# Four cross-attention layers with a state scan and a Gelu feed-forward

A Trainium2 kernel in Tile, and a series of changes to it. Each change is traced through the code, then its result is given.

The kernel takes 4 batches of 1024 tokens of width 256 through four cross-attention layers against 77 context tokens, with a state recurrence after the first layer and a Gelu feed-forward at the end. `stream0` runs the first layer on blocks of 256 tokens. `scan_round` iterates the recurrence over 64 chunks of 16 steps, with a conditional loop for the case where six rounds have not converged, and `stream` runs the rest. The tensor engine multiplies and transposes into the PSUM pools `psS` and `psM`; the vector, scalar and GpSimd engines do the softmax, norms and evacuation, and the sync queue issues the DMAs. Per-batch keys, values and folded matrices come from DRAM into the single-slot pool `bt`, while the `kB` tiles rotate. `drive` interleaves up to `width` generators, one stretch between yields per round, and data dependences and slot rotation order the engines.

## The inputs

The reference program's inputs, by name, type and shape:

~~~text
x: float32 [4, 1024, 256]
ctx_1024: float32 [4, 77, 256]
itok_BxS2_4_31999: int32 [4, 77]
ctxb_2048x64: float32 [4, 77, 64]
mask_1x1xSxS2_if1: int32 [1, 1, 1024, 77]
mask_BxSxS2_bk0: bool [4, 1024, 77]
L0_xattn_A: float32 [64, 64]
L0_xattn_Bmat: float32 [256, 64]
L0_xattn_Cmat: float32 [64, 256]
L0_xattn_W_in: float32 [256, 256]
L0_xattn_b_in: float32 [256]
L0_xattn_W_qkv: float32 [768, 256]
L0_xattn_b_qkv: float32 [768]
L0_xattn_W_o: float32 [256, 256]
L0_xattn_b_o: float32 [256]
L0_xattn_W_prog: float32 [256, 64]
L0_xattn_b_prog: float32 [256]
L0_xattn_g1: float32 [256]
L0_xattn_beta1: float32 [256]
L0_xattn_g2: float32 [256]
L0_xattn_beta2: float32 [256]
L1_xattn_ln_g: float32 [256]
L1_xattn_ln_b: float32 [256]
L1_xattn_wq: float32 [256, 1024]
L1_xattn_bq: float32 [1024]
L1_xattn_wkv: float32 [256, 2048]
L1_xattn_bkv: float32 [2048]
L1_xattn_wo: float32 [1024, 256]
L1_xattn_bo: float32 [256]
L2_xattn_Wq: float32 [256, 256]
L2_xattn_bq: float32 [256]
L2_xattn_Wk: float32 [256, 256]
L2_xattn_bk: float32 [256]
L2_xattn_Wv: float32 [256, 256]
L2_xattn_bv: float32 [256]
L2_xattn_Wo: float32 [256, 256]
L2_xattn_bo: float32 [256]
L2_xattn_ln_g: float32 [256]
L2_xattn_ln_b: float32 [256]
L3_xattn_qn_w: float32 [256]
L3_xattn_qn_b: float32 [256]
L3_xattn_cn_w: float32 [256]
L3_xattn_cn_b: float32 [256]
L3_xattn_n2_w: float32 [256]
L3_xattn_n2_b: float32 [256]
L3_xattn_q_w: float32 [256, 256]
L3_xattn_kv_w: float32 [256, 512]
L3_xattn_proj_w: float32 [256, 256]
L3_xattn_proj_b: float32 [256]
L3_xattn_fc1_w: float32 [256, 1024]
L3_xattn_fc1_b: float32 [1024]
L3_xattn_fc2_w: float32 [1024, 256]
L3_xattn_fc2_b: float32 [256]
~~~

## The kernel

This version passes the check below.

~~~python
from contextlib import ExitStack
import concourse.bass as bass
import concourse.tile as tile
from concourse import mybir
from concourse.masks import make_identity
from concourse._compat import with_exitstack
F32 = mybir.dt.float32
FR = mybir.dt.float32r
BF = mybir.dt.bfloat16
I32 = mybir.dt.int32
U8 = mybir.dt.uint8
AF = mybir.ActivationFunctionType
ALU = mybir.AluOpType
AX = mybir.AxisListType
PSUM = bass.MemoryType.PSUM
DRAM = bass.MemoryType.DRAM
NB, T, D, NK = 4, 1024, 256, 77
EPS = 1e-5
SL = 16
SC = T // SL
SW = (SC + 1) * 2
ROUNDS = 6
NEG = -3.38e38
NT = 2
TB = NT * 128
WA, LA, WB, LB = 6, 2, 4, 10
NX, NE = 6, 4
NCH = 5
ROWS = [128, 128, 128, 128, 104]
def pieces(lo, hi):
    return list(range(lo // 128, (hi - 1) // 128 + 1))
def rounds_of(groups):
    out = []
    for i in range(max(len(g) for g in groups)):
        for j, g in enumerate(groups):
            if i < len(g):
                out.append((j, g[i], i == 0, i == len(g) - 1))
    return out
@with_exitstack
def body(ctx: ExitStack, tc: tile.TileContext, w, out, stop_after=None):
    nc = tc.nc
    pe, dve, act, pool, sp = nc.tensor, nc.vector, nc.scalar, nc.gpsimd, nc.sync
    def mk(p, shape, dt=F32, name="t", **kw):
        if name in SMALL and id(p) in BUFS:
            kw["bufs"] = 8
        elif "bufs" not in kw and name in BUFS.get(id(p), {}):
            kw["bufs"] = BUFS[id(p)][name]
        return p.tile(shape, dt, name=name, tag=kw.pop("tag", name), **kw)
    BUFS = {}
    SMALL = ("lnst", "lnmv", "lnrs", "rs_v", "rs_t", "rs_i", "mx", "sm", "r")
    psS = ctx.enter_context(tc.tile_pool(name="psS", bufs=2, space=PSUM))
    psM = ctx.enter_context(tc.tile_pool(name="psM", bufs=4, space=PSUM))
    dr = ctx.enter_context(tc.tile_pool(name="dr", bufs=1, space=DRAM))
    cst = ctx.enter_context(tc.tile_pool(name="cst", bufs=1))
    rctx = ExitStack()
    scn = rctx.enter_context(tc.tile_pool(name="scn", bufs=1, side="right"))
    def bank():
        return psM.tile([128, 512], F32, name="pm", tag="pm")
    def tbank():
        return psM.tile([128, 512], F32, name="pm", tag="pm")
    def row(p, name):
        t = mk(p, [128, w[name].shape[0]], name="r_" + name)
        sp.dma_start(out=t, in_=w[name].partition_broadcast(128))
        return t
    def col(p, ap, n, name):
        t = mk(p, [128, n], name="c_" + name)
        sp.dma_start(out=t, in_=ap.rearrange("(c p) -> p c", p=128))
        return t
    def load_w(p, ap, name):
        c = ap.shape[0] // 128
        t = mk(p, [128, c, ap.shape[1]], name=name)
        sp.dma_start(out=t, in_=ap.rearrange("(c p) n -> p c n", p=128))
        return t
    def split(dst_hi, dst_lo, src):
        act.copy(dst_hi, src)
        dve.tensor_tensor(dst_lo, src, dst_hi, ALU.subtract)
    ident = mk(cst, [128, 128], name="ident")
    make_identity(nc, ident)
    identb = mk(cst, [128, 128], BF, name="identb")
    dve.tensor_copy(identb, ident)
    m8 = mk(cst, [128, 8], name="m8")
    dve.tensor_reduce(m8, ident.rearrange("p (h d) -> p h d", d=16), AX.X, ALU.add)
    m4 = mk(cst, [128, 4], name="m4")
    dve.tensor_reduce(m4, ident.rearrange("p (h d) -> p h d", d=32), AX.X, ALU.add)
    ones = mk(cst, [128, 128], name="ones")
    dve.memset(ones, 1.0)
    hm = mk(cst, [128, NCH, 8], name="hm")
    dve.memset(hm, 1.0)
    pool.affine_select(hm, hm, pattern=[[128, NCH], [-NK, 8]], base=0,
                       channel_multiplier=1, compare_op=ALU.is_ge, fill=0.0)
    pool.affine_select(hm, hm, pattern=[[-128, NCH], [NK, 8]], base=NK - 1,
                       channel_multiplier=-1, compare_op=ALU.is_ge, fill=0.0)
    causal = mk(cst, [128, NK], BF, name="causal")
    dve.memset(causal, 0.0)
    pool.affine_select(causal, causal, pattern=[[-1, NK]], base=0,
                       channel_multiplier=1, compare_op=ALU.is_ge, fill=NEG)
    def transpose_w(src, nchunk, dst, scale_col=None, k=1.0):
        for kc in range(2):
            for o in range(0, nchunk, 4):
                n = min(4, nchunk - o)
                ps = bank()
                for i in range(n):
                    pe.transpose(ps[:, i * 128:(i + 1) * 128],
                                 src[:, o + i, kc * 128:(kc + 1) * 128], ident)
                d = dst[:, kc, o * 128:(o + n) * 128]
                if scale_col is None and k == 1.0:
                    act.copy(d, ps[:, :n * 128])
                elif scale_col is None:
                    dve.tensor_scalar(d, ps[:, :n * 128], k, None, ALU.mult)
                else:
                    dve.tensor_scalar(d, ps[:, :n * 128], scale_col[:, kc:kc + 1], k,
                                      ALU.mult, ALU.mult)
    def col_times_w(wt, vec, n, out_t, k=1.0, add=None):
        ps = bank()
        for m in range(n):
            for kc in range(2):
                pe.matmul(ps[:, m:m + 1], lhsT=wt[:, kc, m * 128:(m + 1) * 128],
                          rhs=vec[:, kc:kc + 1], start=kc == 0, stop=kc == 1)
        if add is None:
            dve.tensor_scalar(out_t, ps[:, :n], k, None, ALU.mult)
        else:
            dve.tensor_tensor(out_t, ps[:, :n], add, ALU.add)
            if k != 1.0:
                dve.tensor_scalar(out_t, out_t, k, None, ALU.mult)
    def split_w(p, src, name):
        h = mk(p, list(src.shape), FR, name=name + "h")
        l = mk(p, list(src.shape), FR, name=name + "l")
        split(h, l, src)
        return h, l
    def mm3(o, a, b, start, stop):
        pe.matmul(o, lhsT=a[0], rhs=b[0], start=start, stop=False)
        pe.matmul(o, lhsT=a[0], rhs=b[1], start=False, stop=False)
        pe.matmul(o, lhsT=a[1], rhs=b[0], start=False, stop=stop)
    def rsqrt(p, y, var, n, rows):
        v = mk(p, [128, n], name="rs_v")[:rows]
        t = mk(p, [128, n], name="rs_t")[:rows]
        i = mk(p, [128, n], I32, name="rs_i")[:rows]
        dve.tensor_scalar(v, var, EPS, None, ALU.add)
        dve.tensor_scalar(i, v.bitcast(I32), 1, None, ALU.logical_shift_right)
        dve.tensor_scalar(y.bitcast(I32), i, -1.0, float(0x5F3759DF), ALU.mult, ALU.add)
        dve.tensor_scalar(v, v, -0.5, None, ALU.mult)
        for _ in range(3):
            dve.tensor_tensor(t, y, y, ALU.mult)
            dve.tensor_tensor(t, t, v, ALU.mult)
            dve.scalar_tensor_tensor(y, t, 1.5, y, ALU.add, ALU.mult)
    def ln_hat(p, src, n, rows=128, eng=None, name="xh"):
        st = mk(p, [128, n, 6], name="lnst")
        mv = mk(p, [128, n, 2], name="lnmv")
        rs = mk(p, [128, n], name="lnrs")
        xh = mk(p, [128, n, D], name=name)
        for i in range(n):
            dve.bn_stats(st[:rows, i], src[:rows, i])
            dve.bn_aggr(mv[:rows, i], st[:rows, i])
        rsqrt(p, rs[:rows], mv[:rows, :, 1], n, rows)
        for i in range(n):
            (eng or dve).tensor_scalar(xh[:rows, i], src[:rows, i], mv[:rows, i, 0:1],
                                       rs[:rows, i:i + 1], ALU.subtract, ALU.mult)
        return xh
    def to_T(xh):
        ps = bank()
        for kc in range(2):
            for i in range(NT):
                o = kc * TB + i * 128
                pe.transpose(ps[:, o:o + 128], xh[:, i, kc * 128:(kc + 1) * 128], ident)
        return ps.rearrange("p (c t) -> p c t", c=2)
    def to_T_split(p, xh, one=False):
        h = mk(p, [128, 2, TB], FR, name="xTh")
        l = mk(p, [128, 2, TB], FR, name="xTl")
        ps = to_T(xh)
        if one:
            act.activation(h, ps, AF.Identity, bias=ones[:, 0:1])
            dve.scalar_tensor_tensor(l, ps, 1.0, h, ALU.add, ALU.subtract)
        else:
            split(h, l, ps)
        return h, l
    def q_proj(p, wq, bq, xT):
        qh = mk(p, [128, 2, TB], FR, name="qTh")
        ql = mk(p, [128, 2, TB], FR, name="qTl")
        ps = bank().rearrange("p (m t) -> p m t", m=2)
        for m in range(2):
            sl = slice(m * 128, (m + 1) * 128)
            for kc in range(2):
                mm3(ps[:, m], (wq[0][:, kc, sl], wq[1][:, kc, sl]),
                    (xT[0][:, kc], xT[1][:, kc]), kc == 0, kc == 1)
        for m in range(2):
            act.activation(qh[:, m], ps[:, m], AF.Identity, bias=bq[:, m:m + 1])
            dve.scalar_tensor_tensor(ql[:, m], ps[:, m], bq[:, m:m + 1], qh[:, m], ALU.add, ALU.subtract)
        return qh, ql
    def stile():
        return psS.tile([128, 2, 512], F32, name="S", tag="S")
    def softmax_a(p, S, mult=None):
        sv = S[:, :, :308].rearrange("p j (h k) -> p j h k", k=NK)
        mx = mk(p, [128, 2, 4], name="mx")
        dve.tensor_reduce(mx, sv, AX.X, ALU.max)
        P = mk(p, [128, 8 * NK], name="P")
        pv = P.rearrange("p (j h k) -> p j h k", j=2, k=NK)
        dve.tensor_tensor(pv, sv, mx[:, :, :, None].broadcast_to([128, 2, 4, NK]), ALU.subtract)
        act.activation(P, P, AF.Exp)
        p8 = P.rearrange("p (h k) -> p h k", k=NK)
        if mult is not None:
            pool.tensor_tensor(p8, p8, mult[:, None, :].broadcast_to([128, 8, NK]), ALU.mult)
        return P
    def softmax_b(p, P, eps=None):
        p8 = P.rearrange("p (h k) -> p h k", k=NK)
        sm = mk(p, [128, 8], name="sm")
        dve.tensor_reduce(sm, p8, AX.X, ALU.add)
        if eps is not None:
            dve.tensor_scalar(sm, sm, eps, None, ALU.add)
        r = mk(p, [128, 8], name="r")
        dve.reciprocal(r, sm)
        pool.tensor_tensor(p8, p8, r[:, :, None].broadcast_to([128, 8, NK]), ALU.mult)
    def units(p, n, scores, done, eps=None, mult=None):
        P = {}
        for u in range(n + 2):
            if u >= 2:
                done(u - 2, P.pop(u - 2))
            if u < n:
                S = stile()
                scores(u, S)
                P[u] = softmax_a(p, S, mult(u) if mult else None)
            if 1 <= u <= n:
                softmax_b(p, P[u - 1], eps)
            if u < n + 1:
                yield
    def evac_T(eT, P, ti):
        for c0, n in ((0, 3), (3, 2)):
            tp = tbank()
            for c in range(c0, c0 + n):
                r = ROWS[c]
                pe.transpose(tp[:r, (c - c0) * 128:(c - c0) * 128 + 128], P[:, c * 128:c * 128 + r], ident)
            v = tp.rearrange("p (c t) -> p c t", t=128)
            if n == 3:
                act.copy(eT[:, c0:c0 + 3, ti * 128:(ti + 1) * 128], v[:, :3])
            else:
                act.copy(eT[:, 3, ti * 128:(ti + 1) * 128], v[:, 0])
                act.copy(eT[:104, 4, ti * 128:(ti + 1) * 128], v[:104, 1])
    def pv(ps, V, eT, off, groups):
        for g, c, st, en in rounds_of(groups):
            r = ROWS[c]
            o = off + g * 32
            pe.matmul(ps[32 * g:32 * g + 32, :], lhsT=V[:r, c, o:o + 32], rhs=eT[:r, c, :],
                      start=st, stop=en, tile_position=(0, 32 * g))
    def tokmm(ps, lhs, rhs, n):
        for t in range(NT):
            for c in range(n):
                pe.matmul(ps[:, t], lhsT=lhs(c, t), rhs=rhs(c), start=c == 0, stop=c == n - 1)
    def out_proj(oT, wo, xb, dst):
        ps = bank().rearrange("p (t d) -> p t d", d=D)
        tokmm(ps, lambda c, t: oT[:, c, t * 128:(t + 1) * 128], lambda c: wo[:, c], 2)
        dve.tensor_tensor(dst, ps, xb, ALU.add)
    def rowb(r):
        return r[:, None, :].broadcast_to([128, NT, D])
    def add_row(p, src, r, name="xb"):
        t = mk(p, [128, NT, D], name=name)
        pool.tensor_tensor(t, src, rowb(r), ALU.add)
        return t
    def toks(ap, b, i):
        return ap[b, i * TB:(i + 1) * TB].rearrange("(i p) d -> p i d", p=128)
    def drive(gens, width, lag):
        gens, live, n = list(gens), [], 0
        while gens or live:
            if gens and len(live) < width and n >= lag:
                live.append(gens.pop(0))
                n = 0
            n += 1
            for g in list(live):
                if next(g, 1) is not None:
                    live.remove(g)
            if not live:
                n = lag
    xcr = mk(scn, [128, 2, NB, NK], name="xcr")
    xch = mk(scn, [128, 2, NB, NK], name="xch")
    with tc.tile_pool(name="ctxp", bufs=2, side="right") as cp:
        for b in range(NB):
            ct = mk(cp, [128, 1, D], name="ct")
            sp.dma_start(out=ct[:NK, 0], in_=w["ctx_1024"][b])
            ch = ln_hat(cp, ct, 1, rows=NK, name="ch")
            ps = bank()
            for i, s in enumerate((ct, ch)):
                for kc in range(2):
                    o = (2 * i + kc) * 128
                    pe.transpose(ps[:, o:o + NK], s[:NK, 0, kc * 128:(kc + 1) * 128], ident[:NK, :NK])
            v = ps.rearrange("p (i c k) -> p i c k", i=2, k=128)
            act.copy(xcr[:, :, b], v[:, 0, :, :NK])
            dve.tensor_copy(xch[:, :, b], v[:, 1, :, :NK])
    def ctx_affine(p, g, b_):
        t = mk(p, [128, 2, NB, NK], name="cn")
        for kc in range(2):
            dve.tensor_scalar(t[:, kc], xch[:, kc], g[:, kc:kc + 1], b_[:, kc:kc + 1], ALU.mult, ALU.add)
        return t
    def k_blockdiag(p, cn, wk, bk, nh, mask, emit):
        pss = []
        for m in range(2):
            ps = bank()
            for kc in range(2):
                pe.matmul(ps[:, :NB * NK], lhsT=wk[:, kc, m * 128:(m + 1) * 128],
                          rhs=cn[:, kc].rearrange("p b k -> p (b k)"), start=kc == 0, stop=kc == 1)
            pss.append(ps)
        for b in range(NB):
            kf = mk(p, [128, 2, nh, NK], name="kf")
            for m in range(2):
                src = pss[m][:, b * NK:(b + 1) * NK][:, None, :].broadcast_to([128, nh, NK])
                mb = mask[:, :, None].broadcast_to([128, nh, NK])
                if bk is None:
                    dve.tensor_tensor(kf[:, m], src, mb, ALU.mult)
                else:
                    dve.scalar_tensor_tensor(kf[:, m], src, bk[:, m:m + 1], mb, ALU.add, ALU.mult)
            emit(b, kf.rearrange("p m h k -> p m (h k)"))
    def v_packed(p, cn, wv, voff, brow, dh, emit):
        nh = D // dh
        for b in range(NB):
            per = mk(p, [128, 2, 3, NK], name="per")
            pool.tensor_copy(per, cn[:, :, b][:, :, None, :].broadcast_to([128, 2, 3, NK]))
            pf = per.rearrange("p c r k -> p c (r k)")
            vp = mk(p, [128, NCH, D], name="vp")
            for c in range(NCH):
                o = (128 * c) % NK
                ps = bank()
                for kc in range(2):
                    pe.matmul(ps[:, :D], lhsT=pf[:, kc, o:o + 128], rhs=wv[:, kc, voff:voff + D],
                              start=kc == 0, stop=kc == 1)
                src = ps[:, :D]
                if brow is not None:
                    dve.tensor_tensor(vp[:, c], src, brow, ALU.add)
                    src = vp[:, c]
                g = nh // 8
                dve.tensor_tensor(vp[:, c].rearrange("p (g h d) -> p g h d", g=g, h=8),
                                  src.rearrange("p (g h d) -> p g h d", g=g, h=8),
                                  hm[:, c][:, None, :, None].broadcast_to([128, g, 8, dh]), ALU.mult)
            emit(b, vp)
    x1m_d = dr.tile([NB, T, D], F32, name="x1m_d")
    s_d = dr.tile([NB, 64, T], F32, name="s_d")
    Ut = mk(scn, [128, SL, SW], name="Ut")
    Z = mk(scn, [128, SL, SW], name="Z")
    AT = mk(cst, [128, 128], name="AT")
    A2 = mk(cst, [128, 128], name="A2")
    dve.memset(A2, 0.0)
    sp.dma_start(out=A2[0:64, 0:64], in_=w["L0_xattn_A"])
    sp.dma_start(out=A2[64:128, 64:128], in_=w["L0_xattn_A"])
    ps = bank()
    pe.transpose(ps[:, :128], A2, ident)
    act.copy(AT, ps[:, :128])
    dve.memset(Ut[:, SL - 1, 0:2], 0.0)
    dve.memset(Z[:, SL - 1, :], 0.0)
    with tc.tile_pool(name="wA", bufs=1, side="right") as wa, tc.tile_pool(name="bA", bufs=1, side="right") as ba:
        g1 = col(wa, w["L0_xattn_g1"], 2, "g1")
        be1 = col(wa, w["L0_xattn_beta1"], 2, "be1")
        g2 = col(wa, w["L0_xattn_g2"], 2, "g2")
        be2 = col(wa, w["L0_xattn_beta2"], 2, "be2")
        bqkv = col(wa, w["L0_xattn_b_qkv"], 6, "bqkv")
        bin_c = col(wa, w["L0_xattn_b_in"], 2, "bin")
        KA, VA = [None] * NB, [None] * NB
        woT = mk(wa, [128, 2, D], name="woT")
        wqT = mk(wa, [128, 2, D], name="wqT")
        bq = mk(wa, [128, 2], name="bq")
        wu = mk(wa, [128, 2, 64], name="wu")
        bu = mk(wa, [128, 1], name="bu")
        bo = row(wa, "L0_xattn_b_o")
        modr = mk(wa, [128, NB, D], name="modr")
        sc = 32 ** -0.5
        with tc.tile_pool(name="pA", bufs=1, side="right") as pa, tc.tile_pool(name="pA2", bufs=2, side="right") as pa2:
            wqkv = load_w(pa, w["L0_xattn_W_qkv"], "wqkv")
            wo = load_w(pa, w["L0_xattn_W_o"], "wo")
            win = load_w(pa, w["L0_xattn_W_in"], "win")
            bmat = load_w(pa, w["L0_xattn_Bmat"], "bmat")
            wprog = load_w(pa, w["L0_xattn_W_prog"], "wprog")
            wT = mk(pa, [128, 2, 768], name="wT")
            transpose_w(wqkv, 6, wT)
            transpose_w(wo, 2, woT)
            for kc in range(2):
                dve.tensor_scalar(wqT[:, kc], wT[:, kc, 0:D], g1[:, kc:kc + 1], sc, ALU.mult, ALU.mult)
            col_times_w(wT, be1, 2, bq, k=sc, add=bqkv[:, 0:2])
            wqA = split_w(wa, wqT, "wqA")
            vb = mk(pa, [128, 2, 128], name="vb")
            dve.tensor_copy(vb, bqkv[:, 4:6, None].broadcast_to([128, 2, 128]))
            ps = bank()
            for kc in range(2):
                pe.matmul(ps[:, :D], lhsT=vb[:, kc], rhs=woT[:, kc], start=kc == 0, stop=kc == 1)
            dve.tensor_tensor(bo, ps[:, :D], bo, ALU.add)
            bu_ps = bank()
            wu_raw = mk(pa, [128, 2, 64], name="wu_raw")
            ps = bank()
            for m in range(2):
                for kc in range(2):
                    pe.matmul(ps[:, m * 64:(m + 1) * 64], lhsT=win[:, kc, m * 128:(m + 1) * 128],
                              rhs=bmat[:, kc], start=kc == 0, stop=kc == 1)
            act.copy(wu_raw, ps[:, :128].rearrange("p (m s) -> p m s", s=64))
            for kc in range(2):
                dve.tensor_scalar(wu[:, kc], wu_raw[:, kc], g2[:, kc:kc + 1], None, ALU.mult)
            for q in (slice(0, 64), slice(64, 128)):
                for kc in range(2):
                    pe.matmul(bu_ps[q, 0:1], lhsT=bmat[:, kc], rhs=bin_c[:, kc:kc + 1], start=kc == 0, stop=False)
                for kc in range(2):
                    pe.matmul(bu_ps[q, 0:1], lhsT=wu_raw[:, kc], rhs=be2[:, kc:kc + 1], start=False, stop=kc == 1)
            act.copy(bu, bu_ps[:, 0:1])
            wpT = mk(pa, [64, D], name="wpT")
            ps = bank()
            for kc in range(2):
                pe.transpose(ps[:64, kc * 128:(kc + 1) * 128], wprog[:, kc], ident)
            act.copy(wpT, ps[:64, :D])
            bprog = row(pa, "L0_xattn_b_prog")
            for b in range(NB):
                cb = mk(pa2, [NK, 64], name="cb")
                sp.dma_start(out=cb, in_=w["ctxb_2048x64"][b])
                ps = bank()
                pe.matmul(ps[:64, 0:1], lhsT=cb, rhs=ones[:NK, 0:1], start=True, stop=True)
                pm = mk(pa2, [64, 128], name="pm_")
                dve.tensor_scalar(pm, ps[:64, 0:1].broadcast_to([64, 128]), 1.0 / NK, None, ALU.mult)
                ps = bank()
                pe.matmul(ps[:, :D], lhsT=pm, rhs=wpT, start=True, stop=True)
                dve.tensor_tensor(modr[:, b], ps[:, :D], bprog, ALU.add)
            cn0 = ctx_affine(pa, g1, be1)
            def emitK0(b, kf):
                h = mk(ba, [128, 2, 4 * NK], FR, name=f"KAh{b}")
                l = mk(ba, [128, 2, 4 * NK], FR, name=f"KAl{b}")
                split(h, l, kf)
                KA[b] = (h, l)
            def emitV0(b, vp):
                VA[b] = vp
            k_blockdiag(pa2, cn0, wT[:, :, D:2 * D], bqkv[:, 2:4], 4, m4, emitK0)
            v_pool = ba
            for b in range(NB):
                pass
            class _P:
                def __init__(self):
                    self.i = 0
                def tile(self, shape, dt, name, tag, **kw):
                    if tag == "vp":
                        self.i += 1
                        return ba.tile(shape, dt, name=f"vpA{self.i}", tag=f"vpA{self.i}")
                    return pa2.tile(shape, dt, name=name, tag=tag, **kw)
            v_packed(_P(), cn0, wT, 2 * D, None, 32, emitV0)
        with tc.tile_pool(name="kA", bufs=2, side="right") as k2:
            BUFS[id(k2)] = dict(xb=6, xh=4, xTh=3, xTl=3, qTh=3, qTl=3, P=6, x1=4, x2T=3, x1m=3, oT=3)
            def stream0(b, i):
                x4 = mk(k2, [128, NT, D], name="x4", bufs=6)
                sp.dma_start(out=x4, in_=toks(w["x"], b, i))
                xb = add_row(k2, x4, bo)
                xh = ln_hat(k2, x4, NT)
                yield
                xT = to_T_split(k2, xh)
                yield
                qT = q_proj(k2, wqA, bq, xT)
                yield
                eT = mk(k2, [128, NCH, TB], name="eT", bufs=3)
                def scores(u, S):
                    tk = slice(u * 128, (u + 1) * 128)
                    for j in range(2):
                        mm3(S[:, j, :308], (qT[0][:, j, tk], qT[1][:, j, tk]),
                            (KA[b][0][:, j], KA[b][1][:, j]), True, True)
                yield from units(k2, NT, scores, lambda u, P: evac_T(eT, P, u))
                yield
                oT = mk(k2, [128, 2, TB], name="oT")
                ps = bank().rearrange("p (u t) -> p u t", u=2)
                for u in range(2):
                    pv(ps[:, u], VA[b], eT, u * 128,
                       [pieces(NK * (4 * u + h), NK * (4 * u + h) + NK) for h in range(4)])
                act.copy(oT, ps)
                yield
                x1 = mk(k2, [128, NT, D], name="x1", bufs=3)
                out_proj(oT, woT, xb, x1)
                xh2 = ln_hat(k2, x1, NT)
                yield
                x2T = mk(k2, [128, 2, TB], name="x2T")
                act.copy(x2T, to_T(xh2))
                x1m = mk(k2, [128, NT, D], name="x1m")
                pool.tensor_tensor(x1m, x1, rowb(modr[:, b]), ALU.add)
                sp.dma_start(out=toks(x1m_d, b, i), in_=x1m)
                yield
                ph = slice(64 * (b // 2), 64 * (b // 2) + 64)
                ps = bank()
                for kc in range(2):
                    pe.matmul(ps[ph, :TB], lhsT=wu[:, kc], rhs=x2T[:, kc], start=kc == 0, stop=kc == 1)
                nch = TB // SL
                uv = Ut.rearrange("p j (c b) -> p b c j", b=2)[ph, b % 2, 1 + i * nch:1 + (i + 1) * nch, :]
                dve.tensor_scalar(uv, ps[ph, :TB].rearrange("p (c j) -> p c j", j=SL), bu[ph, 0:1], None, ALU.add)
            drive([stream0(b, i) for b in range(NB) for i in range(T // TB)], WA, LA)
    dG = dr.tile([NB, 128, 2, 2, 16 * NK], F32, name="dG")
    dVW = dr.tile([NB, 128, 10, D], F32, name="dVW")
    dK = [dr.tile([NB, 128, 2, 2, 8 * NK], F32, name=f"dK{l}") for l in (2, 3)]
    dV = [dr.tile([NB, 128, NCH, D], F32, name=f"dV{l}") for l in (2, 3)]
    csb = ctx.enter_context(tc.tile_pool(name="csb", bufs=1))
    wq2 = [mk(csb, [128, 2, D], FR, name=f"wq2{s}") for s in "hl"]
    wq3 = [mk(csb, [128, 2, D], FR, name=f"wq3{s}") for s in "hl"]
    f1 = [mk(csb, [128, 2, 1024], FR, name=f"f1{s}") for s in "hl"]
    wo2 = mk(csb, [128, 2, D], name="wo2")
    wo3 = load_w(csb, w["L3_xattn_proj_w"], "wo3")
    f2 = load_w(csb, w["L3_xattn_fc2_w"], "f2")
    bq2 = mk(csb, [128, 2], name="bq2")
    bq3 = mk(csb, [128, 2], name="bq3")
    bf1 = mk(csb, [128, 8], name="bf1")
    cmat = mk(csb, [64, D], name="cmat")
    sp.dma_start(out=cmat, in_=w["L0_xattn_Cmat"])
    bo1 = row(csb, "L1_xattn_bo")
    bo2 = row(csb, "L2_xattn_bo")
    g2r = row(csb, "L2_xattn_ln_g")
    b2r = row(csb, "L2_xattn_ln_b")
    bo3 = row(csb, "L3_xattn_proj_b")
    bf2 = row(csb, "L3_xattn_fc2_b")
    m2b = mk(csb, [128, 8, NK], BF, name="m2b")
    m2f = mk(csb, [128, 8, NK], name="m2f")
    def scan_round():
        for j in range(SL):
            ps = bank()
            pe.matmul(ps[:, :2 * SC], lhsT=AT, rhs=(Ut[:, SL - 1, 0:2 * SC] if j == 0 else Ut[:, j - 1, 2:SW]),
                      start=True, stop=False)
            pe.matmul(ps[:, :2 * SC], lhsT=AT, rhs=(Z[:, SL - 1, 0:2 * SC] if j == 0 else Z[:, j - 1, 2:SW]),
                      start=False, stop=True)
            act.activation(Z[:, j, 2:SW], ps[:, :2 * SC], AF.Silu)
    Sv = mk(scn, [128, (SC - 1) * 2], name="Sv")
    for r in range(ROUNDS):
        if r == ROUNDS - 1:
            dve.tensor_copy(Sv, Z[:, SL - 1, 2:2 * SC])
        scan_round()
    with tc.tile_pool(name="pB", bufs=1, side="right") as pb, tc.tile_pool(name="pB2", bufs=2, side="right") as pb2:
        mi = mk(pb, [128, 8, NK], I32, name="mi")
        sp.dma_start(out=mi, in_=w["mask_1x1xSxS2_if1"][0, 0].rearrange("(i p) k -> p i k", p=128))
        dve.tensor_copy(m2f, mi)
        dve.tensor_scalar(m2b, m2f, 0.0, -1e9, ALU.is_equal, ALU.mult)
        w2 = {}
        for n in ("Wq", "Wk", "Wv", "Wo"):
            t = mk(pb2, [128, 2, D], name="w2raw")
            sp.dma_start(out=t, in_=w["L2_xattn_" + n].rearrange("(c p) n -> p c n", p=128))
            w2[n] = wo2 if n == "Wo" else mk(pb, [128, 2, D], name="w2" + n)
            transpose_w(t, 2, w2[n], k=0.25 if n == "Wq" else 1.0)
        split(wq2[0], wq2[1], w2["Wq"])
        bqr = col(pb, w["L2_xattn_bq"], 2, "bq2r")
        dve.tensor_scalar(bq2, bqr, 0.25, None, ALU.mult)
        bk2 = col(pb, w["L2_xattn_bk"], 2, "bk2")
        bv2 = row(pb, "L2_xattn_bv")
        def emitK(l):
            def f(b, kf):
                h = mk(pb2, [128, 2, 2, 8 * NK], FR, name="kst")
                split(h[:, 0], h[:, 1], kf)
                sp.dma_start(out=dK[l][b], in_=h.bitcast(F32))
            return f
        def emitV(l):
            def f(b, vp):
                sp.dma_start(out=dV[l][b], in_=vp)
            return f
        k_blockdiag(pb2, xcr, w2["Wk"], bk2, 8, m8, emitK(0))
        v_packed(pb2, xcr, w2["Wv"], 0, bv2, 16, emitV(0))
        qn_w = col(pb, w["L3_xattn_qn_w"], 2, "qnw")
        qn_b = col(pb, w["L3_xattn_qn_b"], 2, "qnb")
        n2_w = col(pb, w["L3_xattn_n2_w"], 2, "n2w")
        n2_b = col(pb, w["L3_xattn_n2_b"], 2, "n2b")
        cnw = col(pb, w["L3_xattn_cn_w"], 2, "cnw")
        cnb = col(pb, w["L3_xattn_cn_b"], 2, "cnb")
        qw = load_w(pb, w["L3_xattn_q_w"], "qw")
        col_times_w(qw, qn_b, 2, bq3, k=0.25)
        for kc in range(2):
            dve.tensor_scalar(qw[:, kc], qw[:, kc], qn_w[:, kc:kc + 1], 0.25, ALU.mult, ALU.mult)
        split(wq3[0], wq3[1], qw)
        fw = load_w(pb, w["L3_xattn_fc1_w"], "fw")
        fb = col(pb, w["L3_xattn_fc1_b"], 8, "fb")
        col_times_w(fw, n2_b, 8, bf1, add=fb)
        for kc in range(2):
            dve.tensor_scalar(fw[:, kc], fw[:, kc], n2_w[:, kc:kc + 1], None, ALU.mult)
        split(f1[0], f1[1], fw)
        kvw = load_w(pb, w["L3_xattn_kv_w"], "kvw")
        cn3 = ctx_affine(pb2, cnw, cnb)
        k_blockdiag(pb2, cn3, kvw[:, :, 0:D], None, 8, m8, emitK(1))
        v_packed(pb2, cn3, kvw, D, None, 16, emitV(1))
    with tc.tile_pool(name="pC", bufs=1, side="right") as pb, tc.tile_pool(name="pC2", bufs=2, side="right") as pb2:
        lg = col(pb, w["L1_xattn_ln_g"], 2, "lg")
        lb = col(pb, w["L1_xattn_ln_b"], 2, "lb")
        lgr = row(pb, "L1_xattn_ln_g")
        lbr = row(pb, "L1_xattn_ln_b")
        dve.tensor_tensor(lbr, lbr, lgr, ALU.subtract)
        cn1 = ctx_affine(pb2, lg, lb)
        bqc = col(pb, w["L1_xattn_bq"], 8, "bq1")
        bkv = col(pb, w["L1_xattn_bkv"], 16, "bkv1")
        wq1 = load_w(pb, w["L1_xattn_wq"], "wq1")
        wq1T = mk(pb, [128, 8, D], name="wq1T")
        wtl = mk(pb, [128, 8], name="wtl")
        for m in range(8):
            ps = bank()
            for kc in range(2):
                pe.transpose(ps[:, kc * 128:(kc + 1) * 128], wq1[:, kc, m * 128:(m + 1) * 128], ident)
            tmp = mk(pb2, [128, D], name="wtmp")
            dve.tensor_tensor(tmp, ps[:, :D], lbr, ALU.mult)
            dve.tensor_reduce(wtl[:, m:m + 1], tmp, AX.X, ALU.add)
            dve.tensor_tensor(wq1T[:, m], ps[:, :D], lgr, ALU.mult)
        dve.tensor_tensor(wtl, wtl, bqc, ALU.add)
        dve.tensor_scalar(wtl, wtl, 1.0 / D, None, ALU.mult)
        for m in range(8):
            dve.tensor_scalar(wq1T[:, m], wq1T[:, m], wtl[:, m:m + 1], 0.125, ALU.add, ALU.mult)
        wkv = load_w(pb, w["L1_xattn_wkv"], "wkv")
        wo1 = load_w(pb, w["L1_xattn_wo"], "wo1")
        KT = mk(pb, [128, 8, NB, NK], name="KT")
        VT = mk(pb, [128, 8, NB, NK], name="VT")
        for m in range(16):
            ps = bank()
            for kc in range(2):
                pe.matmul(ps[:, :NB * NK], lhsT=wkv[:, kc, m * 128:(m + 1) * 128],
                          rhs=cn1[:, kc].rearrange("p b k -> p (b k)"), start=kc == 0, stop=kc == 1)
            d = (KT if m < 8 else VT)[:, m % 8].rearrange("p b k -> p (b k)")
            dve.tensor_scalar(d, ps[:, :NB * NK], bkv[:, m:m + 1], None, ALU.add)
        Kbd = mk(pb, [128, 8, 2, NK], name="Kbd")
        VS = 282
        Vbd = mk(pb, [128, 128 + 8 * VS], name="Vbd")
        dve.memset(Kbd, 0.0)
        dve.memset(Vbd, 0.0)
        Vv = Vbd[:, 128:].rearrange("p (m s) -> p m s", s=VS)
        for b in range(NB):
            for q in range(2):
                sl = slice(64 * q, 64 * q + 64)
                dve.tensor_copy(Kbd[sl, :, q, :], KT[sl, :, b, :])
                pool.tensor_copy(Vv[sl, :, q * NK:(q + 1) * NK], VT[sl, :, b, :])
            for kc in range(2):
                gst = mk(pb2, [128, 2, 16 * NK], FR, name="gst")
                for p0, n in ((0, 3), (3, 3), (6, 2)):
                    ps = bank()
                    for m in range(p0, p0 + n):
                        pe.matmul(ps[:, (m - p0) * 154:(m - p0 + 1) * 154],
                                  lhsT=wq1T[:, m, kc * 128:(kc + 1) * 128],
                                  rhs=Kbd[:, m].rearrange("p q k -> p (q k)"), start=True, stop=True)
                    split(gst[:, 0, p0 * 154:(p0 + n) * 154], gst[:, 1, p0 * 154:(p0 + n) * 154], ps[:, :n * 154])
                sp.dma_start(out=dG[b][:, :, kc], in_=gst.bitcast(F32))
            for u in range(2):
                vst = mk(pb2, [128, NCH, D], name="vst")
                for c in range(NCH):
                    ms = [m for m in range(4) if 154 * m < 128 * c + 128 and 154 * m + 154 > 128 * c]
                    ps = bank()
                    for i, m in enumerate(ms):
                        mm = 4 * u + m
                        o = 128 + mm * VS + 128 * c - 154 * m
                        pe.matmul(ps[:, :D], lhsT=Vbd[:, o:o + 128], rhs=wo1[:, mm],
                                  start=i == 0, stop=i == len(ms) - 1)
                    act.copy(vst[:, c], ps[:, :D])
                sp.dma_start(out=dVW[b][:, u * NCH:(u + 1) * NCH], in_=vst)
    ne = mk(scn, [128, (SC - 1) * 2], name="ne")
    nm = mk(scn, [128, 1], name="nm")
    fi = mk(scn, [1, 1], I32, name="fi")
    dve.tensor_tensor(ne, Sv, Z[:, SL - 1, 2:2 * SC], ALU.not_equal)
    dve.tensor_reduce(nm, ne, AX.X, ALU.max)
    ps = bank()
    pe.matmul(ps[:1, 0:1], lhsT=nm, rhs=ones[:, 0:1], start=True, stop=True)
    dve.tensor_copy(fi, ps[:1, 0:1])
    with tc.tile_critical():
        rv = nc.values_load(fi[0:1, 0:1], min_val=0, max_val=128)
    with tc.If(rv > 0):
        with tc.For_i(0, SC - ROUNDS, 1):
            scan_round()
    with tc.tile_pool(name="sout", bufs=1, side="right") as so:
        Sf = mk(so, [128, 2, T], name="Sf")
        zv = Z.rearrange("p j (c b) -> p b c j", b=2)
        uv = Ut.rearrange("p j (c b) -> p b c j", b=2)
        for b2 in range(2):
            dve.tensor_tensor(Sf[:, b2].rearrange("p (c j) -> p c j", j=SL), zv[:, b2, 1:, :], uv[:, b2, 1:, :],
                              ALU.add)
            for ph in range(2):
                sp.dma_start(out=s_d[2 * ph + b2], in_=Sf[64 * ph:64 * ph + 64, b2])
    rctx.close()
    with tc.tile_pool(name="bt", bufs=1) as bt, tc.tile_pool(name="kB", bufs=2) as k2:
        BUFS[id(k2)] = dict(x=5, xb=4, xh=2, xTh=4, xTl=4, P=6)
        batch = {}
        def load_batch(b):
            G = mk(bt, [128, 2, 2, 16 * NK], FR, name="G")
            sp.dma_start(out=G.bitcast(F32), in_=dG[b])
            VW = mk(bt, [128, 10, D], name="VW")
            sp.dma_start(out=VW, in_=dVW[b])
            batch[b] = dict(G=G, VW=VW)
        def load_kv(b, l):
            kt = mk(bt, [128, 2, 2, 8 * NK], FR, name=f"K{l}")
            sp.dma_start(out=kt.bitcast(F32), in_=dK[l][b])
            vt = mk(bt, [128, NCH, D], name=f"V{l}")
            sp.dma_start(out=vt, in_=dV[l][b])
            batch[b][l] = (kt, vt)
            if l == 0:
                return
            m3u = mk(bt, [128, 8, NK], U8, name="m3u")
            sp.dma_start(out=m3u, in_=w["mask_BxSxS2_bk0"][b].rearrange("(i p) k -> p i k", p=128))
            m3b = mk(bt, [128, 8, NK], BF, name="m3b")
            dve.tensor_scalar(m3b, m3u, NEG, None, ALU.mult)
            batch[b]["m3b"] = m3b
        def xt(name="x"):
            return mk(k2, [128, NT, D], name=name)
        def stream(b, i):
            xin = xt()
            sp.dma_start(out=xin, in_=toks(x1m_d, b, i))
            st = mk(k2, [64, TB], name="st")
            sp.dma_start(out=st, in_=s_d[b][:, i * TB:(i + 1) * TB])
            yield
            x = xt()
            ps = bank().rearrange("p (t d) -> p t d", d=D)
            tokmm(ps, lambda c, t: st[:, t * 128:(t + 1) * 128], lambda c: cmat, 1)
            dve.tensor_tensor(x, ps, xin, ALU.add)
            yield
            if i == 0:
                load_batch(b)
            bt_ = batch[b]
            xb = add_row(k2, x, bo1)
            xh = ln_hat(k2, x, NT)
            yield
            xT = to_T_split(k2, xh, one=True)
            yield
            G, VW = bt_["G"], bt_["VW"]
            x2 = xt()
            eTs = {}
            def scores(n, S):
                ti, u = n // 2, n % 2
                if u == 0:
                    eTs[ti] = mk(k2, [128, 10, 128], name="eT", bufs=NE)
                tk = slice(ti * 128, (ti + 1) * 128)
                for j in range(2):
                    so = S[:, j, :308]
                    cz = i == 0 and ti == 0
                    if cz:
                        pe.matmul(so, lhsT=identb, rhs=causal[:, None, :].broadcast_to([128, 4, NK]),
                                  start=True, stop=False)
                    gs = slice(u * 616 + j * 308, u * 616 + (j + 1) * 308)
                    for kc in range(2):
                        mm3(so, (xT[0][:, kc, tk], xT[1][:, kc, tk]),
                            (G[:, 0, kc, gs], G[:, 1, kc, gs]), not cz and kc == 0, kc == 1)
            def done(n, P):
                u = n % 2
                evac_T(eTs[n // 2][:, u * NCH:(u + 1) * NCH], P, 0)
            yield from units(k2, 2 * NT, scores, done)
            yield
            po = bank().rearrange("p (t d) -> p t d", d=D)
            for t in range(NT):
                for c in range(10):
                    r = ROWS[c % NCH]
                    pe.matmul(po[:, t], lhsT=eTs[t][:r, c], rhs=VW[:r, c], start=c == 0, stop=c == 9)
            dve.tensor_tensor(x2, po, xb, ALU.add)
            x = x2
            for l in range(2):
                if i == 0:
                    load_kv(b, l)
                if l == 0:
                    yield
                    xT = to_T_split(k2, x)
                    yield
                    qT = q_proj(k2, wq2, bq2, xT)
                    mb, wo_, bo_ = m2b, wo2, bo2
                else:
                    xh = ln_hat(k2, x, NT)
                    yield
                    xT = to_T_split(k2, xh)
                    yield
                    qT = q_proj(k2, wq3, bq3, xT)
                    mb, wo_, bo_ = bt_["m3b"], wo3, bo3
                xb = add_row(k2, x, bo_)
                yield
                oT = mk(k2, [128, 2, TB], name="oT")
                pso = None
                K, V = bt_[l]
                eTu = {}
                def scores2(n, S):
                    u, ti = n // NT, n % NT
                    if ti == 0:
                        eTu[u] = mk(k2, [128, NCH, TB], name="eT", bufs=NE)
                    gi = i * NT + ti
                    tk = slice(ti * 128, (ti + 1) * 128)
                    for j in range(2):
                        so = S[:, j, :308]
                        pe.matmul(so, lhsT=identb, rhs=mb[:, gi][:, None, :].broadcast_to([128, 4, NK]),
                                  start=True, stop=False)
                        ks = slice(j * 308, (j + 1) * 308)
                        mm3(so, (qT[0][:, u, tk], qT[1][:, u, tk]),
                            (K[:, 0, u, ks], K[:, 1, u, ks]), False, True)
                def done2(n, P):
                    u, ti = n // NT, n % NT
                    evac_T(eTu[u], P, ti)
                    if ti == NT - 1 and u == 0:
                        later.append(u)
                later = []
                def pv_u(u):
                    ps = bank()
                    pv(ps[:, :TB], V, eTu[u], u * 128, [pieces(154 * g, 154 * g + 154) for g in range(4)])
                    act.copy(oT[:, u], ps[:, :TB])
                for _ in units(k2, 2 * NT, scores2, done2, eps=1e-9 if l == 0 else None,
                               mult=(lambda n: m2f[:, i * NT + n % NT]) if l == 0 else None):
                    yield
                    if later:
                        pv_u(later.pop())
                yield
                pv_u(1)
                yield
                xn = xt()
                out_proj(oT, wo_, xb, xn)
                if l == 0:
                    xh = ln_hat(k2, xn, NT)
                    x = xt()
                    pool.tensor_tensor(x, xh, rowb(g2r), ALU.mult)
                    pool.tensor_tensor(x, x, rowb(b2r), ALU.add)
                else:
                    x = xn
                yield
            xb = add_row(k2, x, bf2)
            xh = ln_hat(k2, x, NT)
            yield
            xT = to_T_split(k2, xh)
            yield
            y = xt()
            h = mk(k2, [128, 8, TB], name="h", bufs=1)
            for j0 in range(0, 8, 2):
                ps = bank().rearrange("p (m t) -> p m t", m=2)
                for j in range(j0, j0 + 2):
                    js = slice(j * 128, (j + 1) * 128)
                    for kc in range(2):
                        mm3(ps[:, j - j0], (f1[0][:, kc, js], f1[1][:, kc, js]),
                            (xT[0][:, kc], xT[1][:, kc]), kc == 0, kc == 1)
                for j in range(j0, j0 + 2):
                    dve.tensor_scalar(h[:, j], ps[:, j - j0], bf1[:, j:j + 1], None, ALU.add)
                yield
            act.activation(h, h, AF.Gelu)
            yield
            po = bank().rearrange("p (t d) -> p t d", d=D)
            for t in range(NT):
                for j in range(8):
                    pe.matmul(po[:, t], lhsT=h[:, j, t * 128:(t + 1) * 128], rhs=f2[:, j],
                              start=j == 0, stop=j == 7)
            dve.tensor_tensor(y, po, xb, ALU.add)
            sp.dma_start(out=toks(out, b, i), in_=y)
        drive([stream(b, i) for b in range(NB) for i in range(T // TB)], WB, LB)
_INS = ["x", "ctx_1024", "ctxb_2048x64", "mask_1x1xSxS2_if1", "mask_BxSxS2_bk0",
        "L0_xattn_A", "L0_xattn_Bmat", "L0_xattn_Cmat", "L0_xattn_W_in", "L0_xattn_b_in", "L0_xattn_W_qkv",
        "L0_xattn_b_qkv", "L0_xattn_W_o", "L0_xattn_b_o", "L0_xattn_W_prog", "L0_xattn_b_prog", "L0_xattn_g1",
        "L0_xattn_beta1", "L0_xattn_g2", "L0_xattn_beta2",
        "L1_xattn_ln_g", "L1_xattn_ln_b", "L1_xattn_wq", "L1_xattn_bq", "L1_xattn_wkv", "L1_xattn_bkv",
        "L1_xattn_wo", "L1_xattn_bo",
        "L2_xattn_Wq", "L2_xattn_bq", "L2_xattn_Wk", "L2_xattn_bk", "L2_xattn_Wv", "L2_xattn_bv", "L2_xattn_Wo",
        "L2_xattn_bo", "L2_xattn_ln_g", "L2_xattn_ln_b",
        "L3_xattn_qn_w", "L3_xattn_qn_b", "L3_xattn_cn_w", "L3_xattn_cn_b", "L3_xattn_n2_w", "L3_xattn_n2_b",
        "L3_xattn_q_w", "L3_xattn_kv_w", "L3_xattn_proj_w", "L3_xattn_proj_b", "L3_xattn_fc1_w",
        "L3_xattn_fc1_b", "L3_xattn_fc2_w", "L3_xattn_fc2_b"]
def kernel(**inputs):
    import numpy as np
    import concourse.bacc as bacc
    from concourse.bass_utils import run_bass_kernel_spmd
    nc = bacc.Bacc("TRN2", target_bir_lowering=False, num_devices=1)
    arrays, w = {}, {}
    for name in _INS:
        a = np.ascontiguousarray(inputs[name])
        arrays[f"in_{name}"] = a
        w[name] = nc.dram_tensor(f"in_{name}", a.shape, mybir.dt.from_np(a.dtype), kind="ExternalInput").ap()
    out = nc.dram_tensor("out_0", (NB, T, D), F32, kind="ExternalOutput").ap()
    with tile.TileContext(nc) as tc:
        body(tc, w, out)
    r = run_bass_kernel_spmd(nc, [arrays], core_ids=[0])
    return r.results[0]["out_0"]
~~~

## The check

Each version is built for the chip and then run in the instruction-level simulator with its race detector on. The run must end, and the outputs must be finite and agree with the reference within bounds. A version can fail by a data race (a PSUM bank conflict among them), a semaphore race, a deadlock, NaN or inf, wrong values, a read of memory that it has not written, or a refusal by the build. The simulator fills memory that was never written with NaN and refuses most reads of bytes that still belong to an earlier tile. Tile gives a tile its slot at its first write; tiles of one tag take their slots in the order in which the code first writes them, while other ready work may be reordered; a deadlock over slots is found when the kernel is built.

## Change 1, to the kernel above

~~~diff
--- before.py
+++ after.py
@@ -660,23 +660,23 @@
             sp.dma_start(out=G.bitcast(F32), in_=dG[b])
             VW = mk(bt, [128, 10, D], name="VW")
             sp.dma_start(out=VW, in_=dVW[b])
-            batch[b] = dict(G=G, VW=VW)
+            m3u = mk(bt, [128, 8, NK], U8, name="m3u")
+            sp.dma_start(out=m3u, in_=w["mask_BxSxS2_bk0"][b].rearrange("(i p) k -> p i k", p=128))
+            m3b = mk(bt, [128, 8, NK], BF, name="m3b")
+            dve.tensor_scalar(m3b, m3u, NEG, None, ALU.mult)
+            batch[b] = dict(G=G, VW=VW, m3b=m3b)
         def load_kv(b, l):
             kt = mk(bt, [128, 2, 2, 8 * NK], FR, name=f"K{l}")
             sp.dma_start(out=kt.bitcast(F32), in_=dK[l][b])
             vt = mk(bt, [128, NCH, D], name=f"V{l}")
             sp.dma_start(out=vt, in_=dV[l][b])
             batch[b][l] = (kt, vt)
-            if l == 0:
-                return
-            m3u = mk(bt, [128, 8, NK], U8, name="m3u")
-            sp.dma_start(out=m3u, in_=w["mask_BxSxS2_bk0"][b].rearrange("(i p) k -> p i k", p=128))
-            m3b = mk(bt, [128, 8, NK], BF, name="m3b")
-            dve.tensor_scalar(m3b, m3u, NEG, None, ALU.mult)
-            batch[b]["m3b"] = m3b
         def xt(name="x"):
             return mk(k2, [128, NT, D], name=name)
         def stream(b, i):
+            if i == 0:
+                load_batch(b)
+            bt_ = batch[b]
             xin = xt()
             sp.dma_start(out=xin, in_=toks(x1m_d, b, i))
             st = mk(k2, [64, TB], name="st")
@@ -687,14 +687,13 @@
             tokmm(ps, lambda c, t: st[:, t * 128:(t + 1) * 128], lambda c: cmat, 1)
             dve.tensor_tensor(x, ps, xin, ALU.add)
             yield
-            if i == 0:
-                load_batch(b)
-            bt_ = batch[b]
             xb = add_row(k2, x, bo1)
             xh = ln_hat(k2, x, NT)
             yield
             xT = to_T_split(k2, xh, one=True)
             yield
+            if i == 0:
+                load_kv(b, 0)
             G, VW = bt_["G"], bt_["VW"]
             x2 = xt()
             eTs = {}
@@ -723,6 +722,7 @@
                 for c in range(10):
                     r = ROWS[c % NCH]
                     pe.matmul(po[:, t], lhsT=eTs[t][:r, c], rhs=VW[:r, c], start=c == 0, stop=c == 9)
+                yield
             dve.tensor_tensor(x2, po, xb, ALU.add)
             x = x2
             for l in range(2):
@@ -802,16 +802,14 @@
                     for kc in range(2):
                         mm3(ps[:, j - j0], (f1[0][:, kc, js], f1[1][:, kc, js]),
                             (xT[0][:, kc], xT[1][:, kc]), kc == 0, kc == 1)
-                for j in range(j0, j0 + 2):
-                    dve.tensor_scalar(h[:, j], ps[:, j - j0], bf1[:, j:j + 1], None, ALU.add)
-                yield
-            act.activation(h, h, AF.Gelu)
-            yield
+                    act.activation(h[:, j], ps[:, j - j0], AF.Gelu, bias=bf1[:, j:j + 1])
+                yield
             po = bank().rearrange("p (t d) -> p t d", d=D)
             for t in range(NT):
                 for j in range(8):
                     pe.matmul(po[:, t], lhsT=h[:, j, t * 128:(t + 1) * 128], rhs=f2[:, j],
                               start=j == 0, stop=j == 7)
+                yield
             dve.tensor_tensor(y, po, xb, ALU.add)
             sp.dma_start(out=toks(out, b, i), in_=y)
         drive([stream(b, i) for b in range(NB) for i in range(T // TB)], WB, LB)
~~~

The change loads `m3u` and `m3b` in `load_batch`, calls it at the top of `stream`, adds an earlier `load_kv(b, 0)`, fuses the bias into the Gelu activation and adds yields. Two things are to be checked: whether the single `m3b` slot is rewritten only after the previous batch's last `scores2` read, and whether the two `load_kv(b, 0)` calls leave `scores2` and `pv_u` reading filled `K0` and `V0` tiles.

Number the stretches of `stream` between yields from 0; `drive` advances each live stream one stretch per round. There are 43, so under `WB, LB` = 4, 10 batch 0 starts in rounds 0, 10, 20, 30 and stream (1, 0) in round 43, where its `m3b` write stands. Stream (0, 3) reads the old `m3b` in stretches 26 to 29, rounds 56 to 59. The first reader of the new tile is (1, 0) in stretch 26, round 69. The write waits for its one slot; nothing in rounds 56 to 59 needs it, so the wait ends.

`load_kv(b, 0)` stands in stretch 4, round 47, and in stretch 12, round 55. Stream (0, 3) last reads `K0` in round 48 and `V0` in round 51, and the first pair of DMAs waits for those. Nothing reads that pair; its slots free once it is written, and the second pair fills them. `K, V = bt_[l]` runs in stretch 15, after `batch[b][l] = (kt, vt)` has named the second pair, so `scores2` and `pv_u` read filled tiles.

Verdict: it passes the check.

Result: the version passed the check.

## Change 2, on top of change 1

~~~diff
--- before.py
+++ after.py
@@ -23,7 +23,7 @@
 NEG = -3.38e38
 NT = 2
 TB = NT * 128
-WA, LA, WB, LB = 6, 2, 4, 10
+WA, LA, WB, LB = 5, 3, 4, 14
 NX, NE = 6, 4
 NCH = 5
 ROWS = [128, 128, 128, 128, 104]
@@ -49,7 +49,8 @@
     BUFS = {}
     SMALL = ("lnst", "lnmv", "lnrs", "rs_v", "rs_t", "rs_i", "mx", "sm", "r")
     psS = ctx.enter_context(tc.tile_pool(name="psS", bufs=2, space=PSUM))
-    psM = ctx.enter_context(tc.tile_pool(name="psM", bufs=4, space=PSUM))
+    psT = ctx.enter_context(tc.tile_pool(name="psT", bufs=2, space=PSUM))
+    psM = ctx.enter_context(tc.tile_pool(name="psM", bufs=2, space=PSUM))
     dr = ctx.enter_context(tc.tile_pool(name="dr", bufs=1, space=DRAM))
     cst = ctx.enter_context(tc.tile_pool(name="cst", bufs=1))
     rctx = ExitStack()
@@ -57,7 +58,7 @@
     def bank():
         return psM.tile([128, 512], F32, name="pm", tag="pm")
     def tbank():
-        return psM.tile([128, 512], F32, name="pm", tag="pm")
+        return psT.tile([128, 512], F32, name="pt", tag="pt")
     def row(p, name):
         t = mk(p, [128, w[name].shape[0]], name="r_" + name)
         sp.dma_start(out=t, in_=w[name].partition_broadcast(128))
@@ -653,7 +654,7 @@
                 sp.dma_start(out=s_d[2 * ph + b2], in_=Sf[64 * ph:64 * ph + 64, b2])
     rctx.close()
     with tc.tile_pool(name="bt", bufs=1) as bt, tc.tile_pool(name="kB", bufs=2) as k2:
-        BUFS[id(k2)] = dict(x=5, xb=4, xh=2, xTh=4, xTl=4, P=6)
+        BUFS[id(k2)] = dict(x=NX, xb=3, xh=3, xTh=3, xTl=3, P=5)
         batch = {}
         def load_batch(b):
             G = mk(bt, [128, 2, 2, 16 * NK], FR, name="G")
@@ -726,8 +727,6 @@
             dve.tensor_tensor(x2, po, xb, ALU.add)
             x = x2
             for l in range(2):
-                if i == 0:
-                    load_kv(b, l)
                 if l == 0:
                     yield
                     xT = to_T_split(k2, x)
@@ -743,6 +742,8 @@
                     mb, wo_, bo_ = bt_["m3b"], wo3, bo3
                 xb = add_row(k2, x, bo_)
                 yield
+                if i == 0 and l == 0:
+                    load_kv(b, 1)
                 oT = mk(k2, [128, 2, TB], name="oT")
                 pso = None
                 K, V = bt_[l]
~~~

The change gives `tbank` its own two-bank pool `psT`, leaves two banks in `psM`, resizes the `kB` rotations, alters widths and lags, and issues `load_kv(b, 1)` once, earlier. Two things are to be checked: whether two `psM` banks cover every tile held at once, including `pss` and a `po` kept across a yield, and whether `K1` and `V1` are refilled only after the previous batch's last reads.

The Trainium skill's page "PSUM — Partial Sum Buffer" gives eight banks; two `S` tiles take four, `pt` two, `pm` two. `k_blockdiag` holds two `pss` tiles and takes no third before its four batches have read them. `stream` has 43 stretches between yields, numbered from 0, and a stream starts every 14 rounds. `po` is held over stretches 10 to 12 and 40 to 42; other banks, and all of `stream0`'s, are evacuated in their own stretch. At stretch 40 the younger streams are at 26, which takes no bank, and 12, which frees its `po`. At 41 they are at 27 and 13, and 13 takes one. While a younger `po` is in stretch 11, stretches 39 and 25 take one bank in turn. Two suffice.

`load_kv(b, 1)` stands in stretch 15, round 71 for stream (1, 0). Stream (0, 3) reads `K1` in rounds 68 to 71, and `drive` advances it first. It last reads `V1` in round 74, so that DMA waits; the new `V1` is first read in round 86, and no earlier work needs it.

Verdict: it passes the check.

Result: the version passed the check.

## Change 3, on top of change 2

~~~diff
--- before.py
+++ after.py
@@ -23,7 +23,7 @@
 NEG = -3.38e38
 NT = 2
 TB = NT * 128
-WA, LA, WB, LB = 5, 3, 4, 14
+WA, LA, WB, LB = 6, 2, 4, 10
 NX, NE = 6, 4
 NCH = 5
 ROWS = [128, 128, 128, 128, 104]
@@ -654,7 +654,7 @@
                 sp.dma_start(out=s_d[2 * ph + b2], in_=Sf[64 * ph:64 * ph + 64, b2])
     rctx.close()
     with tc.tile_pool(name="bt", bufs=1) as bt, tc.tile_pool(name="kB", bufs=2) as k2:
-        BUFS[id(k2)] = dict(x=NX, xb=3, xh=3, xTh=3, xTl=3, P=5)
+        BUFS[id(k2)] = dict(x=5, xb=4, xh=2, xTh=4, xTl=4, P=6)
         batch = {}
         def load_batch(b):
             G = mk(bt, [128, 2, 2, 16 * NK], FR, name="G")
@@ -803,14 +803,16 @@
                     for kc in range(2):
                         mm3(ps[:, j - j0], (f1[0][:, kc, js], f1[1][:, kc, js]),
                             (xT[0][:, kc], xT[1][:, kc]), kc == 0, kc == 1)
-                    act.activation(h[:, j], ps[:, j - j0], AF.Gelu, bias=bf1[:, j:j + 1])
-                yield
+                for j in range(j0, j0 + 2):
+                    dve.tensor_scalar(h[:, j], ps[:, j - j0], bf1[:, j:j + 1], None, ALU.add)
+                yield
+            act.activation(h, h, AF.Gelu)
+            yield
             po = bank().rearrange("p (t d) -> p t d", d=D)
             for t in range(NT):
                 for j in range(8):
                     pe.matmul(po[:, t], lhsT=h[:, j, t * 128:(t + 1) * 128], rhs=f2[:, j],
                               start=j == 0, stop=j == 7)
-                yield
             dve.tensor_tensor(y, po, xb, ALU.add)
             sp.dma_start(out=toks(out, b, i), in_=y)
         drive([stream(b, i) for b in range(NB) for i in range(T // TB)], WB, LB)
~~~

The change restores the earlier widths, lags and `kB` buffer counts, and computes the Gelu over all of `h` after a vector bias add. Two things are to be checked: whether five `x` and two `xh` slots let four interleaved streams proceed without a circular wait, and whether `h`, with one slot, is fully written and activated before its matmuls and released before the next stream writes it.

`stream` now has 42 stretches between yields, numbered from 0, so streams start in rounds 0, 10, 20, 30, 42. `x` tiles live over stretches 0–1, 1–2, 12–14, 22, 22–25, 33–34 and 41; `x2` takes its slot at its write in 12. The fullest round is 43, with streams in 33, 23, 13 and 1, which hold one, one, one and two: five. `xh` tiles live over 2–3, 22, 23–24 and 34–35. In round 44, stretch 34 writes a second `xh`, the older tile is read out in 24, and stretch 2 takes the freed slot. Written order itself fits both counts, so each wait for them points at earlier code; the `bt` refills that wait for later reads are themselves first read after those. No circle forms.

Eight `dve.tensor_scalar(h[:, j], ps[:, j - j0], bf1[:, j:j + 1], None, ALU.add)` fill `h` in stretches 36 to 39. `act.activation(h, h, AF.Gelu)` in 40 depends on all eight, and the 16 matmuls in 41 depend on it. The next stream is then in stretch 31 or 29, so its first `h` write is written five or seven rounds after the last read.

Verdict: it passes the check.

Result: the version passed the check.

## Change 4, on top of change 2

~~~diff
--- before.py
+++ after.py
@@ -23,7 +23,7 @@
 NEG = -3.38e38
 NT = 2
 TB = NT * 128
-WA, LA, WB, LB = 5, 3, 4, 14
+WA, LA, WB, LB = 6, 2, 4, 10
 NX, NE = 6, 4
 NCH = 5
 ROWS = [128, 128, 128, 128, 104]
@@ -654,7 +654,7 @@
                 sp.dma_start(out=s_d[2 * ph + b2], in_=Sf[64 * ph:64 * ph + 64, b2])
     rctx.close()
     with tc.tile_pool(name="bt", bufs=1) as bt, tc.tile_pool(name="kB", bufs=2) as k2:
-        BUFS[id(k2)] = dict(x=NX, xb=3, xh=3, xTh=3, xTl=3, P=5)
+        BUFS[id(k2)] = dict(x=NX, xb=4, xh=3, xTh=2, xTl=2, P=6)
         batch = {}
         def load_batch(b):
             G = mk(bt, [128, 2, 2, 16 * NK], FR, name="G")
~~~

The change sets the widths and lags to 6, 2, 4, 10 and resizes the `kB` rotations, with `xTh` and `xTl` at two slots and `xb` and `P` raised. Two things are to be checked: whether two `xTh` and `xTl` slots serve four interleaved streams without a circular wait, and whether the single-slot `bt` tiles are refilled at the shorter lag without waiting on work queued behind them.

Number the stretches of `stream` between yields from 0. There are 43, so stream (0, 3) starts in round 30 and (1, 0), (1, 1), (1, 2) in rounds 43, 53, 63. `xTh` is written in stretches 3, 13, 24, 35 and last read in 7, 14, 25, 39. In round 66 (0, 3) is in stretch 36 and holds one slot. (1, 1) takes the second in stretch 13. (1, 2), in stretch 3, transposes into a `pm` bank and finds no `xTh` slot for `act.activation(h, ps, AF.Identity, bias=ones[:, 0:1])`.

In round 67 (1, 0), in stretch 24, fills the other `pm` bank; its `xTh` comes behind that of (1, 2). (1, 1) then needs a bank for `q_proj`, the last reader of its `xTh`, and (0, 3) needs banks in stretches 38 and 39, behind that one. Two banks wait for `xTh`, and two `xTh` slots wait for banks.

Batch 1's `bt` refills wait only on reads written before their own readers. Batch 2's `G` needs the `scores` of (1, 2), which never run: the build deadlocks.

Verdict: it deadlocks.

Result: the version deadlocked.

~~~text
DeadlockException: Deadlock detected!
Tile G_9762 (needed by I-9763, InstDMACopy from kernel.py::661) is waiting for a slot of tag 'G' (without tag= or offset=, a tile's tag is its name) of pool 'bt' (bufs=1); all of that tag's slots are held by G_6798.
Tile VW_9764 (needed by I-9765, InstDMACopy from kernel.py::663) is waiting for a slot of tag 'VW' (without tag= or offset=, a tile's tag is its name) of pool 'bt' (bufs=1); all of that tag's slots are held by VW_6800.
Tile K0_10041 (needed by I-10042, InstDMACopy from kernel.py::671) is waiting for a slot of tag 'K0' (without tag= or offset=, a tile's tag is its name) of pool 'bt' (bufs=1); all of that tag's slots are held by K0_7077.
[cut]
~~~

## Change 5, on top of change 2

~~~diff
--- before.py
+++ after.py
@@ -23,7 +23,7 @@
 NEG = -3.38e38
 NT = 2
 TB = NT * 128
-WA, LA, WB, LB = 5, 3, 4, 14
+WA, LA, WB, LB = 6, 2, 4, 10
 NX, NE = 6, 4
 NCH = 5
 ROWS = [128, 128, 128, 128, 104]
@@ -475,7 +475,8 @@
                 nch = TB // SL
                 uv = Ut.rearrange("p j (c b) -> p b c j", b=2)[ph, b % 2, 1 + i * nch:1 + (i + 1) * nch, :]
                 dve.tensor_scalar(uv, ps[ph, :TB].rearrange("p (c j) -> p c j", j=SL), bu[ph, 0:1], None, ALU.add)
-            drive([stream0(b, i) for b in range(NB) for i in range(T // TB)], WA, LA)
+            with tc.manual_schedule():
+                drive([stream0(b, i) for b in range(NB) for i in range(T // TB)], WA, LA)
     dG = dr.tile([NB, 128, 2, 2, 16 * NK], F32, name="dG")
     dVW = dr.tile([NB, 128, 10, D], F32, name="dVW")
     dK = [dr.tile([NB, 128, 2, 2, 8 * NK], F32, name=f"dK{l}") for l in (2, 3)]
@@ -654,7 +655,7 @@
                 sp.dma_start(out=s_d[2 * ph + b2], in_=Sf[64 * ph:64 * ph + 64, b2])
     rctx.close()
     with tc.tile_pool(name="bt", bufs=1) as bt, tc.tile_pool(name="kB", bufs=2) as k2:
-        BUFS[id(k2)] = dict(x=NX, xb=3, xh=3, xTh=3, xTl=3, P=5)
+        BUFS[id(k2)] = dict(x=5, xb=4, xh=2, xTh=4, xTl=4, P=6)
         batch = {}
         def load_batch(b):
             G = mk(bt, [128, 2, 2, 16 * NK], FR, name="G")
@@ -813,7 +814,8 @@
                 yield
             dve.tensor_tensor(y, po, xb, ALU.add)
             sp.dma_start(out=toks(out, b, i), in_=y)
-        drive([stream(b, i) for b in range(NB) for i in range(T // TB)], WB, LB)
+        with tc.manual_schedule():
+            drive([stream(b, i) for b in range(NB) for i in range(T // TB)], WB, LB)
 _INS = ["x", "ctx_1024", "ctxb_2048x64", "mask_1x1xSxS2_if1", "mask_BxSxS2_bk0",
         "L0_xattn_A", "L0_xattn_Bmat", "L0_xattn_Cmat", "L0_xattn_W_in", "L0_xattn_b_in", "L0_xattn_W_qkv",
         "L0_xattn_b_qkv", "L0_xattn_W_o", "L0_xattn_b_o", "L0_xattn_W_prog", "L0_xattn_b_prog", "L0_xattn_g1",
~~~

The change wraps both `drive` calls in `tc.manual_schedule()`, sets widths and lags to 6, 2, 4, 10 and resizes the `kB` rotations. Two things are to be checked: whether five `x` and two `xh` slots are each released, in written order, before their next first write, and whether the previous batch's last reads of `G`, `VW` and `m3b` are written ahead of `load_batch` at the top of `stream`.

`stream` has 43 stretches between yields, numbered from 0, so streams start in rounds 0, 10, 20, 30, 43. In round 43 they are in 33, 23, 13 and 0, holding one `x` each, four of five. In round 44 stretch 34 writes `xh` while the one from 23 is read in 24, two of two. Both rotations fit the written order.

`load_batch(1)` stands in round 43. Stream (0, 3) read `G` by round 37 and `VW` by round 41, but `m3b` is read in stretches 26 to 29: rounds 46 to 49 for (0, 2), rounds 56 to 59 for (0, 3). In written order VectorE stops at `dve.tensor_scalar(m3b, m3u, NEG, None, ALU.mult)` until those reads are done.

In round 44 `to_T_split` of (0, 2) fills one of two `psM` banks and `q_proj` of (0, 3) the other; each is freed by a VectorE instruction behind the `m3b` write. `tokmm` of (1, 0) needs a third bank, so TensorE stops before round 46. VectorE waits for TensorE's `m3b` reads, TensorE for VectorE's evacuations: a deadlock.

Verdict: it deadlocks.

Result: the version deadlocked.

~~~text
DeadlockException: Deadlock detected!
Tile K0_7082 (needed by I-7083, InstDMACopy from kernel.py::672) is waiting for a slot of tag 'K0' (without tag= or offset=, a tile's tag is its name) of pool 'bt' (bufs=1); all of that tag's slots are held by K0_4829.
Tile m3b_6809 (needed by I-6810, InstTensorScalarPtr from kernel.py::668) is waiting for a slot of tag 'm3b' (without tag= or offset=, a tile's tag is its name) of pool 'bt' (bufs=1); all of that tag's slots are held by m3b_4781.
Tile pm_6874 (needed by I-6875, InstMatmult from kernel.py::247) is waiting for a slot of tag 'pm' (without tag= or offset=, a tile's tag is its name) of pool 'psM' (bufs=2); all of that tag's slots are held by pm_6845, pm_6854.
If the tiles on a line above must be live at the same time, raise bufs= for their tag or give some of them another tag.
[cut]
~~~

## Change 6, to the kernel above

~~~diff
--- before.py
+++ after.py
@@ -653,14 +653,18 @@
                 sp.dma_start(out=s_d[2 * ph + b2], in_=Sf[64 * ph:64 * ph + 64, b2])
     rctx.close()
     with tc.tile_pool(name="bt", bufs=1) as bt, tc.tile_pool(name="kB", bufs=2) as k2:
-        BUFS[id(k2)] = dict(x=5, xb=4, xh=2, xTh=4, xTl=4, P=6)
+        BUFS[id(k2)] = dict(x=NX, xb=3, xh=3, xTh=3, xTl=3, P=5)
         batch = {}
         def load_batch(b):
             G = mk(bt, [128, 2, 2, 16 * NK], FR, name="G")
             sp.dma_start(out=G.bitcast(F32), in_=dG[b])
             VW = mk(bt, [128, 10, D], name="VW")
             sp.dma_start(out=VW, in_=dVW[b])
-            batch[b] = dict(G=G, VW=VW)
+            m3u = mk(bt, [128, 8, NK], U8, name="m3u")
+            sp.dma_start(out=m3u, in_=w["mask_BxSxS2_bk0"][b].rearrange("(i p) k -> p i k", p=128))
+            m3b = mk(bt, [128, 8, NK], BF, name="m3b")
+            dve.tensor_scalar(m3b, m3u, NEG, None, ALU.mult)
+            batch[b] = dict(G=G, VW=VW, m3b=m3b)
         def load_kv(b, l):
             kt = mk(bt, [128, 2, 2, 8 * NK], FR, name=f"K{l}")
             sp.dma_start(out=kt.bitcast(F32), in_=dK[l][b])
~~~

The change resizes the `kB` rotations and adds an `m3u` and `m3b` load to `load_batch` beside the one kept in `load_kv`. Two things are to be checked: whether three slots each of `xb`, `xTh` and `xTl` serve four interleaved streams without a circular wait, and whether the successive `m3b` tiles can take their one slot in written order with `scores2` reading the current one.

`stream` has 40 stretches between yields, numbered from 0, and a stream starts every 10 rounds. `xTh` and `xTl` live over stretches 3–7, 11–12, 22–23 and 33–37; ten rounds apart, stretches 33, 23 and 3 share a round, and three slots hold them. `xb` lives over 2–10, 12–20, 23–31 and 32–39. Stretches 32, 12 and 2 fall in one round and take all three slots, so the tile of stretch 23 waits. Only `out_proj` in 31 reads it. The oldest stream frees a slot in 39 with `dve.tensor_tensor(y, po, xb, ALU.add)`, which needs nothing from the waiting tile; the waiting stream is then in 29. The `x` tile kept for that `add_row` still fits six slots. Five `P` slots are one short when stretches 25, 15 and 5 share a round; the sixth tile waits for `evac_T` in 26, which needs only earlier tiles.

`m3b` is written in stretches 2 and 21, rounds 42 and 61 for stream (1, 0). Stream (0, 3) reads the old tile in rounds 54 to 57, so the first write waits for these, and none of them needs it. That tile has no reader: `batch[b]["m3b"] = m3b` replaces it in 21, and `bt_["m3b"]` is taken in 23. Its slot passes to the second tile, which `scores2` reads from round 64.

Verdict: it passes the check.

Result: the version passed the check.
